# A change to a kernel

A Trainium2 kernel in raw Bass. Each change is traced through the code before it is run; then its result is given, and at the end why.

## The inputs

The reference program's inputs, by name, type and shape:

~~~text
x: float32 [6250, 64]
src: int32 [200000]
dst: int32 [200000]
edge_attr_64: float32 [200000, 64]
L0_gnn_Wl1: float32 [64, 64]
L0_gnn_bl1: float32 [64]
L0_gnn_Wr1: float32 [64, 64]
L0_gnn_br1: float32 [64]
L0_gnn_We1: float32 [64, 64]
L0_gnn_att1: float32 [64]
L0_gnn_bo1: float32 [64]
L0_gnn_Wl2: float32 [64, 64]
L0_gnn_bl2: float32 [64]
L0_gnn_Wr2: float32 [64, 64]
L0_gnn_br2: float32 [64]
L0_gnn_We2: float32 [64, 64]
L0_gnn_att2: float32 [64]
L0_gnn_bo2: float32 [64]
L0_gnn_Wskip: float32 [64, 64]
L0_gnn_bskip: float32 [64]
L1_gnn_eps: float32 []
L1_gnn_W1: float32 [64, 64]
L1_gnn_b1: float32 [64]
L1_gnn_W2: float32 [64, 64]
L1_gnn_b2: float32 [64]
L1_gnn_gamma: float32 [64]
L1_gnn_beta: float32 [64]
L2_gnn_qk_w: float32 [64, 64]
L2_gnn_qk_b: float32 [64]
L2_gnn_v_w: float32 [64, 64]
L2_gnn_v_b: float32 [64]
L2_gnn_o_w: float32 [64, 64]
L2_gnn_o_b: float32 [64]
L2_gnn_ln_g: float32 [64]
L2_gnn_ln_b: float32 [64]
L3_gnn_W1: float32 [64, 128]
L3_gnn_b1: float32 [128]
L3_gnn_W2: float32 [128, 64]
L3_gnn_b2: float32 [64]
~~~

## The kernel

This version passes the check below. Parts that the changes do not touch are left out, as marked.

~~~python
import concourse.bass as bass
from concourse import mybir
from contextlib import ExitStack
import numpy as np
F32 = mybir.dt.float32
BF16 = mybir.dt.bfloat16
I32 = mybir.dt.int32
I16 = mybir.dt.int16
ALU = mybir.AluOpType
ACT = mybir.ActivationFunctionType
AX = mybir.AxisListType
P = 128
N = 6250
D = 64
E = 200000
NT = -(-N // P)
NP = NT * P
GE = 512
# ... lines 19 to 21 left out
NGC = -(-NG // P)
NGP = NGC * P
TG = 4
RING = 8
DRAIN = 4
TURN = 4
HB = 2 * NT
HALF = P // 2
# ... lines 30 to 42 left out
ODD = TAIL - WOVEN * RING
NWC = -(-NW // P)
# ... lines 45 to 48 left out
FREE = 16
# ... lines 50 to 54 left out
class Kit:
# ... lines 56 to 58 left out
    def sb(self, name, shape, dt=F32, ctx=None):
        return (ctx or self.ctx).enter_context(self.nc.sbuf_tensor(name, shape, dt))
    def ps(self, name, shape, dt=F32, ctx=None):
        return (ctx or self.ctx).enter_context(self.nc.psum_tensor(name, shape, dt))
    def sem(self, name):
        self.sems.append(self.held.enter_context(self.nc.semaphore(name)))
        return self.sems[-1]
def clear_gone(pool, k):
    for sem in k.gone_sems:
# ... lines 68 to 91 left out
def layer_norm(nc, k, tag, src, dst, tmp, st, relu_in=False, relu_out=False, add_to=None, filled=0):
    s_in, s_off, s_sq, s_var, s_sd = (k.sem(tag + x) for x in ("_in", "_off", "_sq", "_var", "_sd"))
# ... lines 94 to 96 left out
    with ExitStack() as own:
        bank = k.ps(tag + "_bank", [P, 512], F32, own)
# ... lines 99 to 147 left out
def linear(nc, k, tag, h, w_d, width, out, ident, ring=None, rows_d=None, src_d=None, code_d=None):
    s_w, s_one = k.sem(tag + "_w"), k.sem(tag + "_one")
    s_turned, s_ht, s_made, s_out = (k.sem(tag + x) for x in ("_turned", "_ht", "_made", "_out"))
    groups = tile_groups()
    last = len(groups) - 1
# ... lines 153 to 215 left out
        sb = lambda n, s, d=F32: k.sb("adj_" + n, s, d, ctx)
        self.low = sb("low", [P, NCH + SPARE])
# ... lines 218 to 224 left out
        self.tiles = sb("tiles", [P, 2, NT, WT, WD], BF16)
class Ring:
    def __init__(self, k, tag, ctx):
        self.rows = k.sb(tag + "_rows", [P, RING, GC, D + 1], F32, ctx)
        self.idx = k.sb(tag + "_idx", [P, RING, GC], I32, ctx)
        sem = lambda n: k.ctx.enter_context(k.nc.semaphore(f"{tag}_{n}"))
# ... lines 231 to 235 left out
def store_rows(sp, ring, rows_d, xlr, s_evacuated):
    for a, z in PIECES:
        sp.wait_ge(s_evacuated, z)
        at = slice(a * TG, min(z * TG, NT))
# ... lines 240 to 244 left out
    return sp.snap(group, min_val=0, max_val=NG - 1)
def first_indices(sp, tag, words, ring, src_d):
    pair, group = sp.alloc_register(tag + "_first_pair"), sp.alloc_register(tag + "_first_group")
# ... lines 248 to 266 left out
def prologue(nc, k, ins, x, h, square, stats, vec, eps_sb, identb, iota_node, turns_sb, dst16_d, code_d, scr_d, mm_d, plan, xlr,
             ring, rows_d, xr_d):
    ident, ones = k.ident, k.ones
# ... lines 270 to 274 left out
    s_16, s_out, s_code, s_code_turned, s_code_i = (
        k.sem("pro_" + n) for n in ("dst16", "stored", "code", "code_turned", "code_int"))
    s_off, s_sq, s_var, s_sd, s_h = (k.sem("pro_" + n) for n in ("off", "squared", "var", "sd", "normed"))
    s_one, s_turned, s_ht, s_made, s_evac = (k.sem("pro_" + n) for n in ("one_row", "turned", "ht", "made", "evacuated"))
# ... lines 279 to 288 left out
    low, key, winbase, iota_lo, iota_key, wtab = (plan.low, plan.key, plan.winbase, plan.iota_lo, plan.iota_key,
# ... lines 290 to 293 left out
    with ExitStack() as own:
        sb = lambda n, sh, d=F32: k.sb("pro_" + n, sh, d, own)
# ... lines 296 to 301 left out
        whole = sb("whole", [P, 2, NGC])
# ... lines 303 to 329 left out
        first = sb("first", [P, NWC])
        last = sb("last", [P, NWC])
# ... lines 332 to 339 left out
        def load_chunks(sp):
            rows = ins["dst_row"].rearrange("(c e) -> c e", e=P)
# ... lines 342 to 344 left out
        def load_groups(sp):
            rows = ins["dst_row"].rearrange("(g e) -> g e", e=GE)
# ... lines 347 to 659 left out
def gat_edges(nc, k, tag, ea_d, src_d, dst16_d, code_d, rows_d, xr_d, we_d, att_d, acc, top, ident,
# ... lines 661 to 668 left out
    s_g, s_id, rows, idx = ring.s_g, ring.s_id, ring.rows, ring.idx
    s_hot = [k.sem(f"{tag}_hot_{x}") for x in ("first", "even", "odd")]
    s_used = [k.sem(f"{tag}_used_{x}") for x in ("first", "even", "odd")]
# ... lines 672 to 684 left out
    with ExitStack() as own:
        sb = lambda n, sh, d=F32: k.sb(f"{tag}_{n}", sh, d, own)
# ... lines 687 to 706 left out
        sps = [k.ps(f"{tag}_sps{j}", [P, 512], F32, own) for j in range(2)]
# ... lines 708 to 712 left out
        def _(sp):
# ... lines 714 to 717 left out
            group = sp.alloc_register(tag + "_group")
            pair = sp.alloc_register(tag + "_sp_pair")
# ... lines 720 to 732 left out
            def range_parts(u):
# ... lines 734 to 739 left out
                blocks = [sp.snap(half[0], min_val=0, max_val=HB), sp.snap(half[1], min_val=1, max_val=HB - 1)]
# ... lines 741 to 806 left out
        def _(dve):
            dve.sem_inc(s["sum"], FREE + 3)
# ... lines 809 to 843 left out
            pair = dve.alloc_register(tag + "_dve_pair")
# ... lines 845 to 866 left out
            def turn(i, woven):
                tiles = [dve.snap(r, min_val=0, max_val=IDLE) for r in carry]
                for u in range(TURN):
# ... lines 870 to 877 left out
                    near = dstb[:, bass.ds((i & 1) * TURN + u, 1), :].rearrange("p a e -> p (a e)") if woven else dstb[:, ODD + u, :]
# ... lines 879 to 943 left out
        def _(act):
            for n in ("fifth", "weight", "evac"):
                act.sem_inc(s[n], FREE)
            if second:
                for level in range(3):
                    for j, (a, z) in enumerate(PARTS):
# ... lines 950 to 952 left out
                        act.activation(part, rest[:, a:z, :] if level else xlr[:, a:z, D:2 * D], ACT.Copy).then_inc(s_part, 1)
# ... lines 954 to 963 left out
            act.sem_inc(s_empty, 2)
            act.sem_inc(s_stored, 16)
            def visit(step, u, drained=False):
# ... lines 967 to 971 left out
                act.activation(shrink[:, (u - 2) % 4:(u - 2) % 4 + 1], oldtop[:, (u - 2) % 4:(u - 2) % 4 + 1], ACT.Exp,
                               bias=newtop[:, j:j + 1], scale=-1.0)
                act.drain().then_inc(s["weight"], 1)
                if not drained:
                    j = u % 2
                    act.wait_ge(s["message"], count("message", step, 0))
                    act.wait_ge(s["score"], count("score", step, 2))
                    act.activation(relu[:, j, :], mps[j][:, 0:GE // 2], ACT.Copy, scale=0.2).then_inc(s["fifth"], 1)
                j = (u - 2) % 2
                act.wait_ge(s["turned"], count("turned", step, 2))
                act.wait_ge(s["sum"], count("sum", step, 4))
                act.activation(wtsT[:, j, :], tps[:], ACT.Copy).then_inc(s["evac"], 1)
            def empty(step, u, slot, part):
                act.wait_ge(s_window, step + 1)
                to = plan.tiles[:, bass.ds(slot, 1), :, part, :]
                act.activation(to.rearrange("p a h d -> p (a h) d"),
                               counts[u % 2][:, 0:WD * NT].rearrange("p (d h) -> p h d", h=NT), ACT.Copy).then_inc(s_empty, 1)
# ... lines 989 to 1004 left out
            def rest_and_drain(first_step, slot, first_part, parts):
# ... lines 1006 to 1020 left out
            with act.Fori(0, half - second) as i:
                slot = act.snap(i & 1, min_val=0, max_val=1)
# ... lines 1023 to 1034 left out
        def _(pe):
            pe.wait_ge(s_w, 32)
            for n in ("score", "turned"):
                pe.sem_inc(s[n], FREE)
            pe.sem_inc(s_set, 1)
            pe.wait_ge(s_set, 3)
            tails = pe.value_load(turns_sb[0:1, 0:1], min_val=1, max_val=(VTAB - TAIL) // TURN)
            for sem in s_used:
                pe.sem_inc(sem, 1)
# ... lines 1044 to 1046 left out
            def count_edges(step, bank):
# ... lines 1048 to 1060 left out
                pe.matmul(bank[:, 0:WD * NT], none[:, 0:P], none[:], start=False, stop=True).then_inc(s_window, 1)
            def turn(i, woven, first=False):
                visits(i * RING, RING, i, woven, first)
            def visits(first_step, many, filled, woven, first=False, back=None, slot=0):
                for u in range(many):
# ... lines 1066 to 1083 left out
                    pe.wait_ge(s["weight"], count("weight", step, 2))
                    pe.wait_ge(s["evac"], count("evac", step, 3))
# ... lines 1086 to 1090 left out
                    if not (first and u < 3):
                        pe.wait_ge(s["evac"], count("evac", step, 3))
# ... lines 1093 to 1097 left out
                        last.then_inc(s["sum"], 1)
# ... lines 1099 to 1104 left out
                    last.then_inc(s["score"], 1)
# ... lines 1106 to 1113 left out
            with pe.Fori(0, tails) as i:
                visits(i * TURN + TAIL, TURN, i + WOVEN, False, back=pe.snap(behind, min_val=ODD - 3, max_val=RING - 3),
                       slot=ODD)
                pe.reg_mov(behind, RING - 3)
            for u in range(DRAIN):
                step = tails * TURN + (TAIL + u)
                if u == 0:
# ... lines 1121 to 1126 left out
                    last.then_inc(s["score"], 1)
                if u < 2:
                    j = (u - 2) % 2
                    pe.wait_ge(s["weight"], count("weight", step, 2))
                    pe.wait_ge(s["evac"], count("evac", step, 3))
# ... lines 1132 to 1134 left out
                if u < 3:
                    j, v = (u - 3) % 2, ODD + (TURN + u - 3)
                    pe.wait_ge(s["evac"], count("evac", step, 3))
# ... lines 1138 to 1141 left out
                    last.then_inc(s["sum"], 1)
                count_edges(TAIL + u, counts[u % 2])
@phase
def gat_merge(nc, k, tag, acc, top, filled=0):
    s_diff, s_exp = k.sem(tag + "_merge_diff"), k.sem(tag + "_merge_exp")
    k.sems.append(k.adjacency_stored[0])
    with ExitStack() as own:
        odd = k.sb(tag + "_odd_top", [P, NT], F32, own)
# ... lines 1150 to 1153 left out
        scale = lambda p, j, a: fall[p, j, a:NT].unsqueeze(2).to_broadcast([p.stop - p.start, NT - a, D + 1])
        low, high, every = slice(0, HALF), slice(HALF, P), slice(0, P)
        bank = k.ps(tag + "_bank", [P, 512], F32, own)
# ... lines 1157 to 1164 left out
        def _(dve):
# ... lines 1166 to 1175 left out
            dve.wait_ge(s_exp, 1)
# ... lines 1177 to 1183 left out
        def _(act):
            act.wait_ge(s_diff, 1)
            act.activation(fall[:], fall[:], ACT.Exp).then_inc(s_exp, 1)
        if filled:
            @block.tensor
            def _(pe):
                pe.wait_ge(s_exp, 1)
                fill(pe, k, bank, filled)
def gat_mean(nc, k, acc, out, bias_sb, st, add=None):
    with nc.Block() as block:
        @block.vector
        def _(dve):
            whole = acc[:].rearrange("p (t b) f -> p t b f", b=2)[:, :, 0, :]
# ... lines 1197 to 1207 left out
def propagate(nc, k, tag, adj_d, src, parts, out, deg, scale=None, eps_sb=None, bias=None, out_d=None):
    HOLD = 4
    s_in = [k.sem(f"{tag}_in{j}") for j in range(HOLD)]
    s_scaled, s_part, s_rest, s_mm, s_st, s_out = (
        k.sem(tag + x) for x in ("_scaled", "_part", "_rest", "_mm", "_staged", "_out"))
    s_stored = k.sem(tag + "_stored")
    W = 3 * D + 1
# ... lines 1215 to 1217 left out
    with ExitStack() as own:
        adj = k.sb(tag + "_adj", [P, HOLD, NT * P], BF16, own)
# ... lines 1220 to 1228 left out
        def _(sp):
            def tile(t, b):
                sp.wait_ge(s_mm, t + 1)
                sp.dma_start(adj[:, b, :], adj_d[bass.ds(t, 1), :, :].rearrange("a p f -> (a p) f")).then_inc(s_in[b], 16)
# ... lines 1233 to 1237 left out
            if out_d is not None:
                for a, z in ((0, most), (most, full)):
                    sp.wait_ge(s_out, z + 2)
                    sp.dma_start(out_d[a * P:z * P, :].rearrange("(t p) f -> p t f", p=P), out[:, a:z, :]).then_inc(s_stored, 16)
                sp.wait_ge(s_out, NT + 2)
# ... lines 1243 to 1245 left out
        def _(pe):
            pe.sem_inc(s_mm, HOLD)
            pe.wait_ge(s_part, 5)
            def tile(t, turn, b):
                pe.wait_ge(s_st, t + 1)
                pe.wait_ge(s_in[b], turn * 16 + 16)
# ... lines 1252 to 1264 left out
        def _(act):
            act.sem_inc(s_st, 2)
# ... lines 1267 to 1274 left out
            def tile(t, b):
                act.wait_ge(s_mm, t + (HOLD + 1))
                act.wait_ge(s_out, t + 1)
                act.activation(stage[:, b % 2, :], banks[b % 2][:, 0:W], ACT.Copy).then_inc(s_st, 1)
# ... lines 1279 to 1284 left out
        def _(dve):
# ... lines 1286 to 1295 left out
            dve.sem_inc(s_out, 2)
# ... lines 1297 to 1302 left out
            def tile(t, b):
# ... lines 1304 to 1312 left out
                if eps_sb is not None:
                    dve.scalar_tensor_tensor(of_tile(out), of_tile(src), eps_sb[:, 0:1], tmp[:, b, :], ALU.mult, ALU.add
                                             ).then_inc(s_out, 1)
# ... lines 1316 to 1318 left out
                if bias is not None:
                    dve.scalar_tensor_tensor(of_tile(out), tmp[:, b, :], scale[:, bass.ds(t, 1)], of_tile(out), ALU.mult, ALU.add
                                             ).then_inc(s_out, 1)
                else:
                    dve.tensor_scalar(of_tile(out), tmp[:, b, :], scale[:, bass.ds(t, 1)], None, ALU.mult).then_inc(s_out, 1)
# ... lines 1324 to 1329 left out
def mlp(nc, k, tag, h, wa_d, hid, wb_d, bias_row, out, ident):
    s_w, s_one, s_turned, s_ht, s_first, s_hidden, s_made, s_out = (k.sem(tag + x) for x in (
# ... lines 1332 to 1334 left out
    last = len(groups) - 1
    with ExitStack() as own:
# ... lines 1337 to 1341 left out
        hidden = [k.ps(f"{tag}_hp{j}", [P, TG * P], F32, own) for j in range(2)]
        made = [k.ps(f"{tag}_mp{j}", [P, 512], F32, own) for j in range(2)]
# ... lines 1344 to 1352 left out
        def _(pe):
# ... lines 1354 to 1360 left out
            def first(g):
# ... lines 1362 to 1367 left out
            def second(g):
                a, z = groups[g]
                pe.wait_ge(s_hidden, g + 1)
                if g >= 2:
                    pe.wait_ge(s_out, g - 1)
# ... lines 1373 to 1380 left out
            for g in range(1, last + 3):
                if g <= last:
                    turn(g)
                if 1 <= g <= last + 1:
                    first(g - 1)
# ... lines 1386 to 1388 left out
        def _(act):
            for g, (a, z) in enumerate(groups):
# ... lines 1391 to 1394 left out
                act.activation(h2[0:hid, g % 2, 0:n], hidden[g % 2][0:hid, 0:n], ACT.Relu).then_inc(s_hidden, 1)
        @block.vector
        def _(dve):
# ... lines 1398 to 1401 left out
            def give(g):
                a, z = groups[g]
                dve.wait_ge(s_made, g + 1)
                dve.tensor_copy(out[:, a:z, 0:D], made[g % 2][:, 0:(z - a) * D].rearrange("p (t f) -> p t f", f=D)
                                ).then_inc(s_out, 1)
# ... lines 1407 to 1417 left out
def batch_norm(nc, k, z, h, x, ones, gb_d):
    s_g, s_sq, s_mm, s_var, s_sd, s_row, s_bp = (k.sem("bn_" + n) for n in
                                                 ("gb", "sq", "sums", "var", "sd", "row", "bcast"))
    s_off, s_squared, s_both = (k.sem("bn_" + n) for n in ("off", "squared", "both"))
    lastp = N - (NT - 1) * P
    with ExitStack() as own:
        sb = lambda n, s: k.sb("bn_" + n, s, F32, own)
        sq = sb("sq", [P, NT, D])
        both = sb("both", [P, NT, D])
        sums = sb("sums", [P, 2, D])
# ... lines 1428 to 1431 left out
        tot = k.ps("bn_tot", [P, 512], F32, own)
        bp = k.ps("bn_bp", [P, 512], F32, own)
# ... lines 1434 to 1439 left out
        def _(dve):
            dve.memset(sums[:], 0.0)
            dve.drain()
            dve.tensor_reduce(sums[:, 0, :], z[:, 0:NT - 1, :].rearrange("p t f -> p f t"), AX.X, ALU.add)
            dve.drain()
            dve.tensor_tensor(sums[0:lastp, 0, :], sums[0:lastp, 0, :], z[0:lastp, NT - 1, :], ALU.add)
# ... lines 1446 to 1453 left out
            dve.tensor_reduce(sums[:, 1, :], sq[:, 0:NT - 1, :].rearrange("p t f -> p f t"), AX.X, ALU.add)
            dve.drain()
            dve.tensor_tensor(sums[0:lastp, 1, :], sums[0:lastp, 1, :], sq[0:lastp, NT - 1, :], ALU.add)
# ... lines 1457 to 1476 left out
        def _(pe):
            for j in range(2):
                pe.wait_ge(s_sq, j + 1)
                pe.matmul(tot[:, 64 * j:64 * j + D], ones[:], sums[:, j, :], start=True, stop=True).then_inc(s_mm, 1)
            pe.wait_ge(s_row, 1)
            pe.matmul(bp[:, 0:2 * D], ones[0:1, :], row[:].rearrange("o a f -> o (a f)"), start=True, stop=True).then_inc(s_bp, 1)
# ... lines 1483 to 1494 left out
def keys_and_values(nc, k, h, w_d, keys, values, ident):
    s_w, s_one, s_turned, s_ht, s_keys, s_vals, s_kout, s_vout = (
        k.sem("kv_" + x) for x in ("w", "one", "turned", "ht", "keys", "values", "keys_out", "values_out"))
    groups = tile_groups()
    last = len(groups) - 1
    with ExitStack() as own:
# ... lines 1501 to 1503 left out
        turned = [k.ps(f"kv_tp{j}", [P, TG * P], F32, own) for j in range(2)]
        kp = [k.ps(f"kv_kp{j}", [P, TG * P], F32, own) for j in range(2)]
        vp = [k.ps(f"kv_vp{j}", [P, 512], F32, own) for j in range(2)]
# ... lines 1507 to 1516 left out
        def _(pe):
# ... lines 1518 to 1524 left out
            def apply(g):
# ... lines 1526 to 1528 left out
                if g >= 2:
                    pe.wait_ge(s_kout, g - 1)
                    pe.wait_ge(s_vout, g - 1)
                    pe.nop(nofuse=True)
# ... lines 1533 to 1537 left out
                op.then_inc(s_vals, 1)
            turn(0)
            fill(pe, k, kp[1], 10)
            pe.wait_ge(s_w, 48)
            pe.wait_ge(s_one, 1)
            for g in range(1, last + 1):
                turn(g)
                apply(g - 1)
            apply(last)
        @block.scalar
        def _(act):
            for g, (a, z) in enumerate(groups):
                act.wait_ge(s_turned, g + 1)
                if g >= 2:
                    act.wait_ge(s_vals, g - 1)
                n = (z - a) * P
                act.activation(ht[0:D, g % 2, 0:n], turned[g % 2][0:D, 0:n], ACT.Copy).then_inc(s_ht, 1)
        @block.vector
        def _(dve):
            dve.memset(ht[D:D + 1, :, :], 1.0).then_inc(s_one, 1)
            for g, (a, z) in enumerate(groups):
                n = (z - a) * P
                dve.wait_ge(s_keys, g + 1)
                dve.tensor_copy(keys[:, a:z, :].rearrange("p t n -> p (t n)"), kp[g % 2][:, 0:n]).then_inc(s_kout, 1)
                dve.wait_ge(s_vals, g + 1)
                dve.tensor_copy(values[:, a:z, :].rearrange("p t f -> p (t f)"), vp[g % 2][:, 0:(z - a) * D]
                                ).then_inc(s_vout, 1)
@phase
def attention(nc, k, adj_d, keys, values, out, ident, ones):
# ... lines 1567 to 1635 stand in the diff
            with sp.Fori(0, GROUPS // 2 - 1) as i:
                ask_next(i * 2 + 2, 0)
# ... lines 1638 to 1761 stand in the diff
            dve.tensor_reduce(pick[:], ident[:].rearrange("p (a b) -> p a b", b=32)[:, :, 0], AX.X, ALU.add)
            dve.memset(five[:], 5.0)
# ... lines 1764 to 1796 stand in the diff
                dve.drain()
                dve.reciprocal(den[:, 1, 0:tiles], den[:, 0, 0:tiles])
# ... lines 1799 to 1823 stand in the diff
        @block.vector
        def _(dve):
            if scale is not None:
                dve.tensor_tensor(y[:], y[:], scale[:].unsqueeze(1).to_broadcast([P, NT, D]), ALU.mult)
                dve.drain()
                dve.tensor_tensor(y[:], y[:], shift[:].unsqueeze(1).to_broadcast([P, NT, D]), ALU.add)
                dve.drain()
            dve.tensor_tensor(x[:], x[:], y[:], ALU.add)
@phase
def degree_scale(nc, k, deg, dinv):
    s_d, s_r = k.sem("deg_plus"), k.sem("deg_root")
    with nc.Block() as block:
        @block.gpsimd
        def _(pool):
            clear_gone(pool, k)
        @block.vector
        def _(dve):
            dve.tensor_scalar(deg[:, 0:NT], deg[:, 0:NT], 1.0, None, ALU.add).then_inc(s_d, 1)
            dve.wait_ge(s_r, 1)
            dve.reciprocal(dinv[:, 0:NT], dinv[:, 0:NT])
        @block.scalar
        def _(act):
            act.wait_ge(s_d, 1)
            act.activation(dinv[:, 0:NT], deg[:, 0:NT], ACT.Sqrt).then_inc(s_r, 1)
STAGE = "full"
def build(nc, ins, out_d, stage):
    ctx = ExitStack()
    with ctx:
        k = Kit(nc, ctx)
        dram = lambda n, s, d: nc.dram_tensor(n, s, d).ap()
# ... lines 1854 to 1859 left out
        adj_d = dram("adj_scr", (NT, P, NT * P), BF16)
# ... lines 1861 to 1864 left out
        ones = k.sb("ones", [P, P])
# ... lines 1866 to 1871 left out
        k.ones, k.ident = ones, ident
# ... lines 1873 to 1875 left out
        with ExitStack() as lay:
            plan = Counting(k, lay)
            g = node("g_sb", lay)
            for n in (1, 2):
                tag = f"gat{n}"
                with ExitStack() as edges:
# ... lines 1882 to 1890 left out
                    gat_edges(nc, k, tag, ins["ea"], ins["src_g"], dst16_d.rearrange("(g e) -> g e", e=GE), code_d,
                              rows_d, xr_d, ins[f"we{n}"], ins[f"att{n}"], acc, top, ident, iota_node, turns, plan, adj_d, n - 1,
# ... lines 1893 to 1915 left out
        with ExitStack() as own:
            parts = node("gin_parts", own, 3 * D + 1, BF16)
            propagate(nc, k, "gin_sum", adj_d, h, parts, z, deg, eps_sb=eps_sb)
        mlp(nc, k, "gin_mlp", z, ins["gin_w1"], D, ins["gin_w2"], 1, z, ident)
        batch_norm(nc, k, z, h, x, ones, ins["gin_gb"])
# ... lines 1921 to 1924 left out
        with ExitStack() as own:
            keys = k.sb("keys", [P, NT, P], F32, own)
            values = node("values", own)
            keys_and_values(nc, k, h, ins["w_qkv"], keys, values, ident)
            attention(nc, k, adj_d, keys, values, z, ident, ones)
            linear(nc, k, "o_lin", z, ins["w_o"], D, values, ident)
            add_pair(nc, k, z, values, h)
# ... lines 1932 to 1939 left out
        propagate(nc, k, "gcn1_sum", adj_d, h, parts, z, None, scale=dinv)
        mlp(nc, k, "gcn_mlp", z, ins["gcn_w1"], P, ins["gcn_w2"], 0, h, ident)
        propagate(nc, k, "gcn2_sum", adj_d, h, parts, x, None, scale=dinv, bias=vec["gcn_b2"], out_d=out_d)
# ... lines 1943 to 1999 left out
def kernel(**inputs):
# ... lines 2001 to 2004 left out
    ins = {n: nc.dram_tensor(f"in_{n}", v.shape, mybir.dt.from_np(v.dtype), kind="ExternalInput").ap()
# ... lines 2006 to 2010 left out
~~~

## The check

Each version is built for the chip and then run in the instruction-level simulator with its race detector on. The run must end, and the outputs must be finite and agree with the reference within bounds. A version can fail by a data race, a semaphore race, a deadlock, NaN or inf, wrong values, a read of memory that it has not written, or a refusal by the build. The simulator fills memory that was never written with NaN and refuses most reads of bytes that still belong to an earlier tile.

## Change 1, to the kernel above

~~~diff
--- before.py
+++ after.py
@@ -1567,69 +1567,84 @@
     GT = 4
     GROUPS = NT // GT
     LAST = NT - GROUPS * GT
-    PIECE = 7
-    NPC = NT // PIECE
-    SLOTS_IN = 4
-    Q = 4
-    quads = [(a, min(a + Q, NT)) for a in range(0, NT, Q)]
-    NQD = len(quads)
+    W = GT * P
+    U = 2 * W
     END = NT - 1
+    UNITS = END // 2
+    FEW = END // (2 * GT)
+    PIECE = 8
+    NPC = END // PIECE
+    ES, WS, TS = 4, 6, 4
+    LAG = 4
     AHEAD = 64
-    PAIRS = NT // 2
-    LOWS = END // Q * (Q - 1)
     LOW, HIGH = float(np.exp(-5.0)), float(np.exp(5.0))
     s_set, s_ask = k.sem("at_set"), [k.sem(f"at_ask{j}") for j in range(2)]
-    s_in = [k.sem(f"at_in{j}") for j in range(SLOTS_IN)]
-    s_low, s_late, s_sum = k.sem("at_low"), k.sem("at_late"), k.sem("at_sum")
-    s_score, s_exp, s_clip, s_weight, s_quad, s_evac, s_fold, s_out = (
-        k.sem("at_" + n) for n in ("score", "exp", "clipped", "weight", "quad", "evac", "folded", "out"))
+    s_in = [k.sem(f"at_in{j}") for j in range(NPC)]
+    s_low, s_late, s_sum, s_ones = (k.sem("at_" + n) for n in ("low", "late", "sum", "ones"))
+    s_score, s_exp, s_clip, s_weight, s_value, s_evac, s_fold, s_out = (
+        k.sem("at_" + n) for n in ("score", "exp", "clipped", "weight", "value", "evac", "folded", "out"))
     with ExitStack() as own:
         fold = k.sb("at_fold", [P, D], F32, own)
         pick = k.sb("at_pick", [P, 1], F32, own)
         five = k.sb("at_five", [P, 1], F32, own)
         minus = k.sb("at_minus", [P, 1], F32, own)
         ask = k.sb("at_ask", [P, 2, GT, P], F32, own)
-        adj = k.sb("at_adj", [P, SLOTS_IN, GT, PIECE * P], BF16, own)
-        ex = k.sb("at_ex", [P, 5, GT * P], F32, own)
-        wt = k.sb("at_wt", [P, 9, GT * P], F32, own)
-        two = k.sb("at_two", [P, 8, GT * P], F32, own)
-        sums = k.sb("at_sums", [P, GT * P], F32, own)
-        dens = k.sb("at_dens", [P, GT * P], F32, own)
+        adj = k.sb("at_adj", [P, GT, NT * P], BF16, own)
+        ex = k.sb("at_ex", [P, ES, GT, 2, P], F32, own)
+        ex_end = k.sb("at_ex_end", [P, W], F32, own)
+        wt = k.sb("at_wt", [P, WS, GT, 2, P], F32, own)
+        wt_end = k.sb("at_wt_end", [P, W], F32, own)
+        two = k.sb("at_two", [P, TS, GT, 2, P], F32, own)
+        sums = k.sb("at_sums", [P, W], F32, own)
+        dens = k.sb("at_dens", [P, W], F32, own)
         den = k.sb("at_den", [P, 2, GT], F32, own)
-        sps = [k.ps(f"at_s{j}", [P, 512], F32, own) for j in range(4)]
-        vps = k.ps("at_v", [P, 512], F32, own)
-        dps = k.ps("at_d", [P, 512], F32, own)
-        fps = k.ps("at_f", [P, 512], F32, own)
+        sps = [k.ps(f"at_s{j}", [P, U], F32, own) for j in range(2)]
+        vps = [k.ps(f"at_v{j}", [P, W], F32, own) for j in range(2)]
+        dps = k.ps("at_d", [P, W], F32, own)
+        fps = k.ps("at_f", [P, W], F32, own)
         block = own.enter_context(nc.Block())
         @block.gpsimd
         def _(pool):
             clear_gone(pool, k)
-        ex_slot = lambda c: c % 4 if c < END else 4
-        wt_slot = lambda c: c % 8 if c < END else 8
         folded = fps[:, 0:GT * (D + 1)].rearrange("p (a f) -> p a f", f=D + 1)
-        def weights_of(g, c):
-            return g * NT + (c + 1 + AHEAD)
-        def lows_of(g, c):
-            return g * LOWS + ((c // Q * (Q - 1) + c % Q if c >= 0 else c + 1) + 1 + FREE)
-        def directs_of(g, q):
-            return g * NQD + (q + 1 + FREE)
-        def sums_of(g, pair):
-            return g * PAIRS + (pair + 1 + FREE)
-        def quads_of(g, j):
-            return g * NQD + (j + 1 + FREE)
+        def units_in(tiles):
+            return UNITS if tiles == GT else FEW
+        def end_score(tiles):
+            return fps[:, W - tiles * P:W]
+        def blocks(u, tiles):
+            if tiles == GT:
+                return [(2 * u + h, h, slice(0, GT)) for h in range(2)]
+            return [(2 * GT * u + 2 * q + h, h, slice(q, q + 1)) for q in range(GT) for h in range(2)]
+        def turned_unit(bank):
+            return bank[:].rearrange("p (h a d) -> p a h d", h=2, d=P)
+        def flat(unit):
+            return unit.rearrange("p a h d -> p (a h d)")
+        def is_direct(u):
+            return u % 4 == 3
+        def units_of(g, u):
+            return g * (UNITS + 1) + (u + 1 + AHEAD)
+        def lows_of(g, u):
+            return g * (UNITS // 4 * 3) + ((u // 4 * 3 + u % 4) + 1 + AHEAD)
+        def directs_of(g, u):
+            return g * (UNITS // 4 + 1) + (u // 4 + 1 + AHEAD)
+        def sums_of(g, j):
+            return g * (UNITS // 2) + (j + 1)
+        def ones_of(g, jj):
+            return g * (UNITS // 4 + 1) + (jj + 1 + AHEAD)
+        def back(g, u, slots):
+            return units_of(g, u - slots) if u >= slots else units_of(g, u + UNITS - slots - (UNITS + 1))
         @block.sync
         def _(sp):
             def group(g, tiles):
                 for p in range(NPC):
-                    free = weights_of(g, p * PIECE - 22) if p >= 4 else weights_of(g, p * PIECE - 15 if p < 3 else -22)
-                    sp.wait_ge(s_weight, free)
-                    sp.dma_start(adj[:, p % SLOTS_IN, 0:tiles, :],
-                                 adj_d[bass.ds(g * GT, tiles), :, p * PIECE * P:(p + 1) * PIECE * P].rearrange("a p f -> p a f")
-                                 ).then_inc(s_in[p % SLOTS_IN], 16)
-            def ask_next(g, slot):
-                sp.wait_ge(s_score, (g - 1) * NT)
+                    sp.wait_ge(s_weight, units_of(g, (4 * p + 3 if p < NPC - 1 else UNITS) - (UNITS + 1)))
+                    at = slice(p * PIECE * P, ((p + 1) * PIECE if p < NPC - 1 else NT) * P)
+                    sp.dma_start(adj[:, 0:tiles, at], adj_d[bass.ds(g * GT, tiles), :, at].rearrange("a p f -> p a f")
+                                 ).then_inc(s_in[p], 16)
+            def ask_next(g, slot, tiles=GT):
+                sp.wait_ge(s_score, units_of(g - 2, UNITS))
                 sp.nop(nofuse=True)
-                sp.dma_start(ask[:, slot, :, :], keys[:, bass.ds(g * GT, GT), :]).then_inc(s_ask[slot], 16)
+                sp.dma_start(ask[:, slot, 0:tiles, :], keys[:, bass.ds(g * GT, tiles), :]).then_inc(s_ask[slot], 16)
             for slot in range(2):
                 sp.dma_start(ask[:, slot, :, :], keys[:, slot * GT:slot * GT + GT, :]).then_inc(s_ask[slot], 16)
             group(0, GT)
@@ -1638,124 +1653,179 @@
                 group(i * 2 + 1, GT)
                 ask_next(i * 2 + 3, 1)
                 group(i * 2 + 2, GT)
-            sp.wait_ge(s_score, (GROUPS - 1) * NT)
-            sp.dma_start(ask[:, 0, 0:LAST, :], keys[:, GROUPS * GT:NT, :]).then_inc(s_ask[0], 16)
+            ask_next(GROUPS, 0, LAST)
             group(GROUPS - 1, GT)
             group(GROUPS, LAST)
         @block.tensor
         def _(pe):
-            pe.sem_inc(s_quad, FREE)
+            pe.sem_inc(s_score, AHEAD)
+            pe.sem_inc(s_value, AHEAD)
+            pe.sem_inc(s_ones, AHEAD)
             pe.wait_ge(s_set, 1)
-            def scores(g, j, tiles, odd):
-                for c in range(*quads[j]):
-                    if c % Q == Q - 1:
-                        pe.wait_ge(s_exp, directs_of(g, c // Q - 1 if c >= Q else -2))
-                    elif c == 0:
-                        pe.wait_ge(s_exp, directs_of(g, -1))
+            def score(g, u, tiles, odd):
+                if u == UNITS:
+                    if tiles == GT:
+                        pe.wait_ge(s_out, g + 1)
+                    pe.matmul(end_score(tiles), keys[0:D, END, :], ask[0:D, odd, 0:tiles, :].rearrange("p a n -> p (a n)"),
+                              start=True, stop=True).then_inc(s_score, 1)
+                    return
+                if u < 2:
+                    if u == 0:
+                        pe.wait_ge(s_low, lows_of(g, UNITS - 2 - UNITS))
                     else:
-                        pe.wait_ge(s_low, lows_of(g, c - Q))
-                    rows = slice(c % 2 * D, c % 2 * D + D)
-                    pe.matmul(sps[c % 4][:, 0:tiles * P], keys[rows, c, :],
-                              ask[rows, odd, 0:tiles, :].rearrange("p a n -> p (a n)"),
-                              start=True, stop=True).then_inc(s_score, 1)
-            def total(g, j, tiles):
-                a, z = quads[j]
+                        pe.wait_ge(s_exp, directs_of(g, UNITS - 1) - (UNITS // 4 + 1))
+                elif is_direct(u - 2):
+                    pe.wait_ge(s_exp, directs_of(g, u - 2))
+                else:
+                    pe.wait_ge(s_low, lows_of(g, u - 2))
+                for c, h, at in blocks(u, tiles):
+                    rows = slice(h * D, h * D + D)
+                    last = pe.matmul(sps[u % 2][:, h * W + at.start * P:h * W + at.stop * P], keys[rows, c, :], ask[rows, odd, 0:tiles, :].rearrange("p a n -> p (a n)"),
+                                     start=True, stop=True)
+                last.then_inc(s_score, 1)
+            def value(g, u, tiles, odd):
                 w = tiles * P
-                if j == 0:
+                if u == 0:
                     pe.wait_ge(s_evac, g + 1)
-                pe.wait_ge(s_weight, weights_of(g, z - 1))
-                if j == NQD - 1:
+                pe.wait_ge(s_weight, units_of(g, units_in(tiles) if u == UNITS else u))
+                if u == UNITS:
                     for h in range(2):
                         at = slice(h * w // 2, (h + 1) * w // 2)
-                        pe.matmul(vps[h * D:h * D + D, at], values[:, END, :], wt[:, wt_slot(END), at], start=False, stop=True)
-                    for h in range(4):
-                        at = slice(h * w // 4, (h + 1) * w // 4)
-                        last = pe.matmul(dps[32 * h:32 * h + 32, at], ones[:, 0:32], wt[:, wt_slot(END), at],
-                                         start=False, stop=True)
-                    last.then_inc(s_quad, 1)
-                    return
-                for c in range(a, z):
-                    h = c % 2
-                    last = pe.matmul(vps[h * D:h * D + D, 0:w], values[:, c, :], wt[:, wt_slot(c), 0:w],
-                                     start=(c < 2), stop=False)
-                if j % 2 == 1:
-                    pe.wait_ge(s_sum, sums_of(g, z // 2 - 1))
-                    for h in range(4):
-                        last = pe.matmul(dps[32 * h:32 * h + 32, 0:w], ones[:, 0:32], two[:, (j // 2 % 2) * 4 + h, 0:w],
-                                         start=(j == 1), stop=False)
-                last.then_inc(s_quad, 1)
+                        last = pe.matmul(vps[odd][h * D:h * D + D, at], values[:, END, :], wt_end[:, at], start=False, stop=True)
+                else:
+                    for c, h, at in blocks(u, tiles):
+                        last = pe.matmul(vps[odd][h * D:h * D + D, 0:w], values[:, c, :], wt[:, u % WS, at, h, :],
+                                         start=(c < 2), stop=False)
+                last.then_inc(s_value, 1)
+            def total(g, jj, tiles):
+                w = tiles * P
+                if jj == 0:
+                    pe.wait_ge(s_evac, g + 2)
+                if tiles == GT:
+                    pe.wait_ge(s_sum, sums_of(g, 2 * jj + 1))
+                    for i in range(4):
+                        last = pe.matmul(dps[32 * i:32 * i + 32, 0:w], ones[:, 0:32],
+                                         two[:, (2 * jj + i // 2) % TS, :, i % 2, :], start=(jj == 0), stop=False)
+                else:
+                    pe.wait_ge(s_sum, sums_of(g, jj))
+                    for i in range(2 * GT):
+                        last = pe.matmul(dps[32 * (i % 4):32 * (i % 4) + 32, 0:w], ones[:, 0:32],
+                                         two[:, jj % TS, i // 2, i % 2, :], start=(jj == 0 and i < 4), stop=False)
+                last.then_inc(s_ones, 1)
+            def total_end(tiles):
+                w = tiles * P
+                for h in range(4):
+                    at = slice(h * w // 4, (h + 1) * w // 4)
+                    last = pe.matmul(dps[32 * h:32 * h + 32, at], ones[:, 0:32], wt_end[:, at], start=False, stop=True)
+                last.then_inc(s_ones, 1)
             def turn_back(g, tiles):
-                pe.wait_ge(s_evac, g + 2)
+                pe.wait_ge(s_evac, g + 3)
                 pe.wait_ge(s_out, g + 1)
+                pe.wait_ge(s_exp, directs_of(g, UNITS if tiles == GT else 4 * (FEW // 4)))
                 for a in range(tiles):
                     at = slice(a * P, a * P + P)
                     pe.matmul(folded[:, a, 0:D], sums[:, at], fold[:], start=True, stop=True)
                     last = pe.matmul(folded[:, a, D:D + 1], dens[:, at], pick[:], start=True, stop=True)
                 last.then_inc(s_fold, 1)
+            def close(g, odd):
+                for u in range(UNITS + 1 - LAG, UNITS + 1):
+                    value(g, u, GT, odd)
             def group(g, turn, tiles, odd, first=False):
                 pe.wait_ge(s_ask[odd], turn * 16 + 16)
-                pe.nop(nofuse=True)
-                for j in range(NQD):
-                    scores(g, j, tiles, odd)
-                    if j >= 2:
-                        total(g, j - 2, tiles)
+                n = units_in(tiles)
+                for u in range(n):
+                    score(g, u, tiles, odd)
+                    if u >= LAG:
+                        value(g, u - LAG, tiles, odd)
+                        if tiles == GT and (u - LAG) % 4 == 1 and u - LAG >= 5:
+                            total(g, (u - LAG) // 4 - 1, tiles)
                     elif not first:
-                        total(g - 1, NQD - 2 + j, GT)
-                    if j == 3 and not first:
+                        value(g - 1, u + UNITS + 1 - LAG, GT, 1 - odd)
+                        if u == 0:
+                            total(g - 1, UNITS // 4 - 2, GT)
+                        if u == LAG - 1:
+                            total(g - 1, UNITS // 4 - 1, GT)
+                            total_end(GT)
+                    if u == (9 if tiles == GT else n - 1) and not first:
                         turn_back(g - 1, GT)
+                score(g, UNITS, tiles, odd)
+                if tiles == GT:
+                    value(g, UNITS - LAG, tiles, odd)
             group(0, 0, GT, 0, True)
             with pe.Fori(0, GROUPS // 2 - 1) as i:
                 group(i * 2 + 1, i, GT, 1)
                 group(i * 2 + 2, i + 1, GT, 0)
             group(GROUPS - 1, GROUPS // 2 - 1, GT, 1)
             group(GROUPS, GROUPS // 2, LAST, 0)
-            total(GROUPS, NQD - 2, LAST)
-            total(GROUPS, NQD - 1, LAST)
+            for u in range(FEW - LAG, FEW):
+                value(GROUPS, u, LAST, 0)
+            for jj in range(FEW // 2):
+                total(GROUPS, jj, LAST)
+            value(GROUPS, UNITS, LAST, 0)
+            total_end(LAST)
             turn_back(GROUPS, LAST)
             fill(pe, k, sps[0], 12)
         @block.scalar
         def _(act):
-            act.sem_inc(s_exp, FREE)
-            act.sem_inc(s_low, FREE)
-            act.sem_inc(s_evac, 1)
+            act.sem_inc(s_exp, AHEAD)
+            act.sem_inc(s_low, AHEAD)
+            act.sem_inc(s_evac, 2)
             act.wait_ge(s_set, 1)
-            def evacuate(g, tiles):
+            def evacuate(g, tiles, odd):
                 w = tiles * P
-                act.wait_ge(s_quad, quads_of(g, NQD - 1))
+                last = UNITS if tiles == GT else FEW
+                act.wait_ge(s_value, units_of(g, last))
+                act.wait_ge(s_ones, ones_of(g, UNITS // 4 if tiles == GT else FEW // 2))
                 act.wait_ge(s_fold, g + 1)
                 act.nop(nofuse=True)
-                act.activation(sums[:, 0:w], vps[:, 0:w], ACT.Copy)
+                act.activation(sums[:, 0:w], vps[odd][:, 0:w], ACT.Copy)
                 act.activation(dens[:, 0:w], dps[:, 0:w], ACT.Copy).then_inc(s_evac, 1)
-            def direct(g, c, w):
-                act.wait_ge(s_score, g * NT + (c + 1))
-                act.wait_ge(s_weight, weights_of(g, c - 4 if 4 <= c < END else c - 5 if c < 4 else -1))
-                act.activation(ex[:, ex_slot(c), 0:w], sps[c % 4][:, 0:w], ACT.Exp, scale=1.0 / 8.0).then_inc(s_exp, 1)
-            def low(g, c, w):
-                act.wait_ge(s_score, g * NT + (c + 1))
-                act.wait_ge(s_weight, weights_of(g, c - 4 if c >= 4 else c - 5))
-                act.activation(ex[:, ex_slot(c), 0:w], sps[c % 4][:, 0:w], ACT.Relu, bias=five[:], scale=1.0 / 8.0
-                               ).then_inc(s_low, 1)
-            def late(g, c, w):
-                act.wait_ge(s_low, lows_of(g, c))
-                act.activation(ex[:, ex_slot(c), 0:w], ex[:, ex_slot(c), 0:w], ACT.Exp, bias=minus[:]).then_inc(s_late, 1)
-            def group(g, tiles, first=False):
-                w = tiles * P
-                for c in range(0, END, Q):
-                    low(g, c, w)
-                    low(g, c + 1, w)
-                    late(g, c, w)
-                    low(g, c + 2, w)
-                    late(g, c + 1, w)
-                    direct(g, c + 3, w)
-                    late(g, c + 2, w)
-                    if c == Q and not first:
-                        evacuate(g - 1, GT)
-                direct(g, END, w)
-            group(0, GT, True)
-            with act.Fori(1, GROUPS) as g:
-                group(g, GT)
-            group(GROUPS, LAST)
-            evacuate(GROUPS, LAST)
+            def direct(g, u):
+                act.wait_ge(s_score, units_of(g, u))
+                act.wait_ge(s_weight, back(g, u, ES))
+                act.activation(ex[:, u % ES, :, :, :], turned_unit(sps[u % 2]), ACT.Exp, scale=1.0 / 8.0).then_inc(s_exp, 1)
+            def direct_end(g, tiles):
+                act.wait_ge(s_score, units_of(g, units_in(tiles)))
+                act.wait_ge(s_weight, units_of(g - 1, UNITS))
+                act.activation(ex_end[:, 0:tiles * P], end_score(tiles), ACT.Exp, scale=1.0 / 8.0).then_inc(s_exp, 1)
+            def low(g, u):
+                act.wait_ge(s_score, units_of(g, u))
+                act.wait_ge(s_weight, back(g, u, ES))
+                act.activation(ex[:, u % ES, :, :, :], turned_unit(sps[u % 2]), ACT.Relu, bias=five[:], scale=1.0 / 8.0).then_inc(s_low, 1)
+            def late(g, u):
+                act.wait_ge(s_low, lows_of(g, u))
+                act.activation(flat(ex[:, u % ES]), flat(ex[:, u % ES]), ACT.Exp, bias=minus[:]).then_inc(s_late, 1)
+            def group(g, odd, first=False):
+                for u in range(0, UNITS, 4):
+                    low(g, u)
+                    low(g, u + 1)
+                    late(g, u)
+                    low(g, u + 2)
+                    late(g, u + 1)
+                    direct(g, u + 3)
+                    late(g, u + 2)
+                    if u == 4 and not first:
+                        evacuate(g - 1, GT, 1 - odd)
+                direct_end(g, GT)
+            group(0, 0, True)
+            with act.Fori(0, GROUPS // 2 - 1) as i:
+                group(i * 2 + 1, 1)
+                group(i * 2 + 2, 0)
+            group(GROUPS - 1, 1)
+            low(GROUPS, 0)
+            low(GROUPS, 1)
+            late(GROUPS, 0)
+            low(GROUPS, 2)
+            late(GROUPS, 1)
+            direct(GROUPS, 3)
+            late(GROUPS, 2)
+            low(GROUPS, 4)
+            evacuate(GROUPS - 1, GT, 1)
+            low(GROUPS, 5)
+            late(GROUPS, 4)
+            direct_end(GROUPS, LAST)
+            late(GROUPS, 5)
+            evacuate(GROUPS, LAST, 0)
         @block.vector
         def _(dve):
             dve.tensor_tensor(fold[:], ident[:, 0:D], ident[:, D:P], ALU.add)
@@ -1764,33 +1834,45 @@
             dve.memset(minus[:], -5.0)
             dve.drain().then_inc(s_set, 1)
             dve.sem_inc(s_weight, AHEAD)
-            dve.sem_inc(s_sum, FREE)
             dve.sem_inc(s_out, 1)
             dve.sem_inc(s_fold, 1)
-            def clip(g, c, w):
-                e = ex[:, ex_slot(c), 0:w]
-                dve.wait_ge(s_exp, directs_of(g, c // Q))
+            def clip(g, u):
+                e = flat(ex[:, u % ES])
+                dve.wait_ge(s_exp, directs_of(g, u))
                 dve.tensor_scalar(e, e, HIGH, LOW, ALU.min, ALU.max).then_inc(s_clip, 1)
-            def weigh(g, c, tiles):
-                p = c // PIECE
-                whole = c % Q == Q - 1 or c == END
-                view = lambda s: s.rearrange("p (a d) -> p a d", d=P)
-                w = view(wt[:, wt_slot(c), 0:tiles * P])
-                e = view(ex[:, ex_slot(c), 0:tiles * P])
-                a = adj[:, p % SLOTS_IN, 0:tiles, (c % PIECE) * P:(c % PIECE + 1) * P]
-                if c % PIECE == 0:
-                    dve.wait_ge(s_in[p % SLOTS_IN], g * (16 if p == 3 else 32) + 16 * (1 + p // 4))
-                dve.wait_ge(s_quad, quads_of(g, c // Q - 2) if 8 <= c < END else quads_of(g, c // Q - 3) if c < 8 else quads_of(g, -1))
-                if whole:
-                    dve.wait_ge(s_clip, g * NQD + (c // Q + 1))
+            def clip_end(g, tiles):
+                e = ex_end[:, 0:tiles * P]
+                dve.wait_ge(s_exp, directs_of(g, UNITS if tiles == GT else 4 * (FEW // 4)))
+                dve.tensor_scalar(e, e, HIGH, LOW, ALU.min, ALU.max).then_inc(s_clip, 1)
+            def near(u, tiles):
+                if tiles == GT:
+                    return adj[:, :, 2 * u * P:2 * (u + 1) * P]
+                return adj[:, 0, 2 * GT * u * P:2 * GT * (u + 1) * P].rearrange("p (q d) -> p q d", q=GT)
+            def weigh(g, u, tiles):
+                piece = u // 4 if tiles == GT else u
+                view = lambda s: s.rearrange("p a h d -> p a (h d)")
+                w, e, a = view(wt[:, u % WS]), view(ex[:, u % ES]), near(u, tiles)
+                dve.wait_ge(s_in[piece], g * 16 + 16)
+                dve.wait_ge(s_value, back(g, u, WS))
+                if is_direct(u):
+                    dve.wait_ge(s_clip, directs_of(g, u) - AHEAD)
                     dve.tensor_tensor(w, e, a, ALU.mult).then_inc(s_weight, 1)
                 else:
-                    dve.wait_ge(s_late, lows_of(g, c) - FREE)
+                    dve.wait_ge(s_late, lows_of(g, u) - AHEAD)
                     dve.scalar_tensor_tensor(w, e, HIGH, a, ALU.min, ALU.mult).then_inc(s_weight, 1)
-            def join(g, c, w):
-                dve.wait_ge(s_weight, weights_of(g, c + 1))
-                dve.tensor_tensor(two[:, c // 2 % 8, 0:w], wt[:, wt_slot(c), 0:w], wt[:, wt_slot(c + 1), 0:w], ALU.add
-                                  ).then_inc(s_sum, 1)
+            def weigh_end(g, tiles):
+                view = lambda s: s[:, 0:tiles * P].rearrange("p (a d) -> p a d", d=P)
+                dve.wait_ge(s_in[NPC - 1], g * 16 + 16)
+                dve.wait_ge(s_value, units_of(g - 1, UNITS))
+                dve.wait_ge(s_ones, ones_of(g - 1, UNITS // 4))
+                dve.wait_ge(s_clip, directs_of(g, UNITS if tiles == GT else 4 * (FEW // 4)) - AHEAD)
+                dve.tensor_tensor(view(wt_end[:]), view(ex_end[:]), adj[:, 0:tiles, END * P:NT * P], ALU.mult
+                                  ).then_inc(s_weight, 1)
+            def join(g, j):
+                dve.wait_ge(s_weight, units_of(g, 2 * j + 1))
+                jj = j // 2
+                dve.wait_ge(s_ones, ones_of(g, jj - 2) if j >= TS else ones_of(g, jj + UNITS // 4 - 2 - (UNITS // 4 + 1)))
+                dve.tensor_tensor(flat(two[:, j % TS]), flat(wt[:, 2 * j % WS]), flat(wt[:, (2 * j + 1) % WS]), ALU.add).then_inc(s_sum, 1)
             def finish(g, tiles):
                 dve.wait_ge(s_fold, g + 2)
                 dve.tensor_scalar(den[:, 0, 0:tiles], folded[:, 0:tiles, D], 1e-30, None, ALU.max)
@@ -1799,25 +1881,37 @@
                 dve.drain()
                 dve.tensor_tensor(out[:, bass.ds(g * GT, tiles), :], folded[:, 0:tiles, 0:D],
                                   den[:, 1, 0:tiles].unsqueeze(2).to_broadcast([P, tiles, D]), ALU.mult).then_inc(s_out, 1)
-            def group(g, tiles, first=False):
-                for c in range(0, END, Q):
-                    weigh(g, c, tiles)
-                    if c:
-                        join(g, c - 2, tiles * P)
-                    weigh(g, c + 1, tiles)
-                    clip(g, c + 3, tiles * P)
-                    weigh(g, c + 2, tiles)
-                    join(g, c, tiles * P)
-                    weigh(g, c + 3, tiles)
-                    if c == 5 * Q and not first:
+            def group(g, first=False):
+                for u in range(0, UNITS, 4):
+                    weigh(g, u, GT)
+                    if u:
+                        join(g, u // 2 - 1)
+                    weigh(g, u + 1, GT)
+                    clip(g, u + 3)
+                    weigh(g, u + 2, GT)
+                    join(g, u // 2)
+                    weigh(g, u + 3, GT)
+                    if u == 12 and not first:
                         finish(g - 1, GT)
-                clip(g, END, tiles * P)
-                join(g, END - 2, tiles * P)
-                weigh(g, END, tiles)
-            group(0, GT, True)
+                clip_end(g, GT)
+                join(g, UNITS // 2 - 1)
+                weigh_end(g, GT)
+            group(0, True)
             with dve.Fori(1, GROUPS) as g:
-                group(g, GT)
-            group(GROUPS, LAST)
+                group(g)
+            weigh(GROUPS, 0, LAST)
+            weigh(GROUPS, 1, LAST)
+            clip(GROUPS, 3)
+            weigh(GROUPS, 2, LAST)
+            join(GROUPS, 0)
+            weigh(GROUPS, 3, LAST)
+            weigh(GROUPS, 4, LAST)
+            join(GROUPS, 1)
+            clip_end(GROUPS, LAST)
+            weigh(GROUPS, 5, LAST)
+            finish(GROUPS - 1, GT)
+            join(GROUPS, 2)
+            weigh_end(GROUPS, LAST)
             finish(GROUPS, LAST)
 def add_wide(nc, k, x, y, scale=None, shift=None, relu=False):
     with nc.Block() as block:
~~~

### Trace

1. The hunks in order.
   - Constants: W=512, U=1024, END=48, UNITS=24, FEW=6, PIECE=8, NPC=6, ES=4, WS=6, TS=4, LAG=4. NT=49, GROUPS=12 and LAST=1 follow from N.
   - Semaphores: six `s_in`; `s_value` replaces `s_quad`; `s_ones` is new; `s_sum` loses its head start.
   - SBUF: one whole-row `adj`, pair-shaped `ex`, `wt`, `two`, and new `ex_end`, `wt_end`.
   - PSUM: `sps` becomes 2 x [P,1024], `vps` becomes two tensors, `dps` and `fps` stay. End scores go into `fps`.
   - sync: six pieces per group, a new `ask_next`.
   - tensor: `score`, `value`, `total`, `total_end`, `turn_back`, and a special last group.
   - scalar and vector: unit-wise work and a written-out last group.

2. Space. PSUM: 4 + 2 + 1 + 1 = 8 banks, exactly the eight that exist. The old phase used 7. A permanent PSUM tensor would break this, and none is printed. SBUF per partition: adj 50176, ex 16384 + 2048, wt 24576 + 2048, two 16384, ask 4096, sums and dens 4096 give 119808 B. Keys 25088 and values 12544 bring it to 157440. Three node arrays of 12544 bring it to 195072. About 212992 is usable, so roughly 17 KiB remain for hidden small tensors. The full total cannot be formed.

3. Legality. Each score matmul writes `h*W + at` with at most 512 fp32, so it stays in one bank. `turned_unit` gives ACT a three-free-dim read across two banks, and the Trainium skill's advanced page says one instruction may read several PSUM banks. The `wt[:, u % WS, at, h, :]` operand is [P,4,128] with a gap, against a flat 512-wide output. The counts agree; whether the builder insists on equal rank is not printed. `fill(pe, k, sps[0], 12)` now gets a 1024-wide tensor, and the body of `fill` is left out.

4. Are units and tiles matched? Full group: unit u holds c=2u+h, with key rows h*64, as the old `c % 2 * D`. Last group: c=8u+2q+h for u=0..5 covers 0..47, with parity h. END=48 uses rows 0:64, which is even parity. Weights see `adj[:, 0, 8u*P:...]` as [q,(h d)], matching [a,(h d)]. The mapping holds.

5. Score banks. `score(g,u)` for u>=2 waits for ACT's read of u-2. At u=0, `lows_of(g,-2)` = 18g+64, all lows of g-1 (unit 22 is the last). At u=1, `directs_of(g,23)-7` = 7(g-1)+6+64, direct 23 of g-1. For g=0 these are 64 and 63, met by the head start. In the last group u=4 waits low 2 and u=5 waits direct 3. Closed.

6. `ex` and `wt` slots. `back(g,0,4)` is index -5, unit 20 of g-1, slot 0. `back(g,4,6)` is index -3, unit 22, and 22%6=4. A middle case, weigh(g,10), waits value(g,4), slot 4. Group 12 with u=5 waits value(11,23), slot 5. There are 25 weights, values and scores per full group. Group 12 has seven of each, and its end index is 6, as `units_in` gives. The end buffers wait for `units_of(g-1,24)`, and `wt_end` also for `ones_of(g-1,6)`, which is `total_end`.

7. `two` slots. Twelve joins per group; total jj waits for 12g+2jj+2. Join 0 waits ones index -3, total 4 of g-1, which read joins 8 and 9; join 2 waits total 5; join 4 waits total 0. The totals: jj 0..3 at v=5,9,13,17, jj=4 at the next u=0, jj=5 and the end at u=3. That makes seven, equal to UNITS//4+1. Group 12 makes three plus one, and evacuate asks for `ones_of(12,3)`, the fourth. Its eight matmuls per total hit each quadrant twice, with start only on i<4 of jj=0, so no partial sum is wiped.

8. `vps` and `dps`. `s_evac` starts at 2. value(g,0) wants g+1, that is evacuate(g-2), right for the parity buffers. total(g,0) wants g+2, evacuate(g-1), right for the single `dps`. value(g-1,24) is issued at u=3 and value(g,0) at u=4. The h halves are in different quadrants, so starts at c=0 and c=1 do not meet.

9. `fps` now serves two uses. Can the end score collide with DVE's `finish`? For a full group, `score(g,UNITS)` waits `s_out >= g+1`, which is finish(g-1). turn_back(g) waits `directs_of(g,UNITS)` = 7g+7+64, ACT's read of the end score. For group 12 the `s_out` wait is skipped: the matmul to columns 384:512 follows turn_back(11), while finish(11) reads columns 0:260 of the same bank. The PSUM page counts that as a collision if simultaneous. On DVE, however, `clip_end(GROUPS, LAST)` stands before `finish(GROUPS - 1, GT)`. It waits for s_exp 84+2+64, direct_end(12), which waited for the end score. So matmul, ACT read, then DVE read are ordered. `start=True` clears bits, not data, so the folded values survive.

10. Input. `adj` has a single buffer. Piece p of g waits weight(g-1,4p+3), and the last piece waits weight(g-1,24), which includes tile 48. s_in[p] gets 16 once per group; weigh waits 16g+16. In group 12, unit u waits piece u. ask slot 0 receives 16 x 7 = 112 before group 12 (turn 6), and slot 1 gets 96 for group 11 (turn 5). `ask_next(g)` waits for all scores of g-2.

11. Deadlock in a full group. PE at u=9 issues total(g,0), needing evacuate(g-1), which ACT issues after late(g,6). That needs scores through 7 and weights through 3. join(g,4) follows weigh(g,10) and wants total(g,0), whose join 1 is earlier. finish(g-1) follows weigh(g,15), while turn_back(g-1) is at u=9. join(g,10) follows weigh(g,22) and wants total 3 at PE u=21, whose score wants direct 19. No cycle.

12. Deadlock in the last group. turn_back(11) at u=5 wants evacuate(11), placed after low(12,4). evacuate(11) wants value(11,24) and the end total at PE u=3, and fold 12 from turn_back(10). Then end score, direct_end, clip_end, weigh 5, finish(11) proceed. turn_back(12) wants s_out 13, met by finish(11). join 2 and weigh_end release total 2 and value end. It finishes.

13. Same-engine reuse. join reads `wt`, and weigh six units on overwrites it without waiting for s_sum. DVE is strict FIFO by the TensorE page, so the increment of a later instruction covers the earlier ones: weigh(g,6) follows join(g,1), which waits on `s_weight` for weigh(g,3), and weigh(g,3) follows join(g,0). The write starts after that later instruction's increment has been waited for, so join(g,0)'s read is complete. In-place clip and late wait for their producers through s_exp and s_low.

14. Weighing. No counter disagrees at first, middle or last trips. The riskiest new access is the unguarded end score of group 12 in `fps`, closed by `clip_end(GROUPS, LAST)` before `finish(GROUPS - 1, GT)`. What remains is build risk from hidden lines: `fill` on a wide tensor, operand rank and SBUF total. The forecast is a pass.

Verdict before the run: it passes the check (chance of passing: 77 in 100).

### Result

The version passed the check. It also gave the right result on a Trainium2 chip.

## Why change 1 passed

A near version deadlocked:

~~~text
DeadlockException: Deadlock detected!
simulate(): machine quiescent with 30 timeline(s) still parked — deadlock:
  The program has branches, so an instruction said to be still to come may never run.
  Core 0: PE is stuck at I-14121 (Matmult, kernel.py:1694): at_weight (Sem221) is 371 and must be >= 389. Everything found on this core that adds to it has run; DVE I-15400 (TensorTensor, kernel.py:1869) is the last in program order.
  Core 0: SP is stuck at I-15419 (EventSemaphore, just before kernel.py:166): barrier_Pool_Activation_PE_DVE_SP_release (Sem97) is 0 and must be >= 1. PL I-15422 (EventSemaphore, just before kernel.py:68) would add 4, but comes 1 inst
~~~

From that version to this one:

~~~diff
--- before.py
+++ after.py
@@ -1688,5 +1688,5 @@
                 if u == 0:
                     pe.wait_ge(s_evac, g + 1)
-                pe.wait_ge(s_weight, units_of(g, u))
+                pe.wait_ge(s_weight, units_of(g, units_in(tiles) if u == UNITS else u))
                 if u == UNITS:
                     for h in range(2):
@@ -1722,5 +1722,5 @@
                 pe.wait_ge(s_evac, g + 3)
                 pe.wait_ge(s_out, g + 1)
-                pe.wait_ge(s_exp, directs_of(g, UNITS))
+                pe.wait_ge(s_exp, directs_of(g, UNITS if tiles == GT else 4 * (FEW // 4)))
                 for a in range(tiles):
                     at = slice(a * P, a * P + P)
~~~

The short last group could most easily have broken, because it runs six units and an end tile instead of twenty-four and an end tile. Group 12 makes seven weights: `weigh(GROUPS, 0, LAST)` to `weigh(GROUPS, 5, LAST)`, and `weigh_end(GROUPS, LAST)`. From the code, `s_weight` ends at 64 + 12*25 + 7 = 371.

`value(GROUPS, UNITS, LAST, 0)` waits with `units_of(g, units_in(tiles) if u == UNITS else u)`. That is index 6, hence 371. The near version's `units_of(g, u)` asks for 365 + 24 = 389. Its message prints exactly "is 371 and must be >= 389", with every increment already run. The rule is plain: a wait must not exceed what its increments can add.

The second differing line is of the same kind. `direct(GROUPS, 3)` and `direct_end(GROUPS, LAST)` bring `s_exp` to 64 + 84 + 2 = 150. `directs_of(g, ... 4 * (FEW // 4))` asks for 150; `directs_of(g, UNITS)` would ask for 155. That second hang was not run on its own, since PE was already stuck at the earlier `value`.

Full groups keep their counts of 25 and 7 through the same helpers.

The trace in hindsight. The forecast was right. Step 6 decided it: seven weights, and "its end index is 6, as `units_in` gives". Step 9 counted `s_exp` as 84+2+64 for the last group, but quoted the `turn_back` wait only for a full group. Step 12 checked `s_out` for `turn_back(12)` and left its `s_exp` wait, 150 against 150, unwritten. That is a gap in the reasons.



Steps 2 and 3 left the SBUF total, the operand rank and `fill` on a 1024-wide tensor open, resting on left-out lines; the result settles that the build accepts them. The chip result was also right.

To carry over. When a loop body is reused for a shorter last group, recount each semaphore's final value there and compare it with every wait whose index is the full group's end constant, as with `UNITS` against `units_in(tiles)`.
